# A change to a kernel

A Trainium2 kernel in Tile. Each change is traced through the code before it is run; then its result is given, and at the end why.

## The inputs

The reference program's inputs, by name, type and shape:

~~~text
x: float32 [8, 2048, 64]
adj: float32 [2048, 2048]
L0_gnn_H: float32 [2048, 64]
L0_gnn_W: float32 [64, 64]
L0_gnn_W_ind: float32 [64, 64]
L0_gnn_a_node: float32 [64]
L0_gnn_a_gn: float32 [64]
L0_gnn_a_ge: float32 [64]
L0_gnn_fcW: float32 [64, 128]
L0_gnn_fcb: float32 [128]
L0_gnn_av: float32 [128]
L1_gnn_W: float32 [64, 64]
L1_gnn_a: float32 [128, 1]
L2_gnn_intervention_value: float32 [1, 64]
L2_gnn_W1: float32 [64, 128]
L2_gnn_b1: float32 [64]
L2_gnn_W2: float32 [64, 64]
L2_gnn_b2: float32 [64]
L3_gnn_embedding: float32 [2048, 16]
L3_gnn_weight: float32 [16, 3, 64, 64]
L3_gnn_bias: float32 [16, 64]
~~~

## The kernel

This version passes the check below. Parts that the changes do not touch are left out, as marked.

~~~python
from contextlib import ExitStack
import concourse.bass as bass
import concourse.tile as tile
from concourse import mybir
from concourse._compat import with_exitstack
from concourse.masks import make_identity
FP = mybir.dt.float32
FR = mybir.dt.float32r
AF = mybir.ActivationFunctionType
OP = mybir.AluOpType
AX = mybir.AxisListType
PSUM = bass.MemoryType.PSUM
DRAM = bass.MemoryType.DRAM
P = 128
B, N, F = 8, 2048, 64
E = 64
NP = B // 2
NT = N // P
CW = 512
NCW = N // CW
NEG = -1e30
EPS = 1e-5
def half(b2):
    return slice(b2 * 64, (b2 + 1) * 64)
# ... lines 25 to 32 left out
):
# ... lines 34 to 62 left out
    def from_half(pool, col, name):
        ws = []
        for b2 in range(2):
# ... lines 66 to 68 left out
            ws.append(w)
        return ws
    def layer_norm_relu(dst, src, ps, sb, c, tags=("lnc", "lnq")):
# ... lines 72 to 92 left out
    for p in range(NP):
# ... lines 94 to 96 left out
        x.append(xp)
    with ExitStack() as l0:
        w0 = l0.enter_context(tc.tile_pool(name="w0", bufs=1))
        W = block_diag(w0, t["L0_gnn_W"], "W")
# ... lines 101 to 116 left out
        for b2 in range(2):
# ... lines 118 to 120 left out
            fcW.append(w)
# ... lines 122 to 128 left out
            dup.append(d)
            sel.append(s)
# ... lines 131 to 135 left out
            Avp.append(ap)
            Avn.append(an)
# ... lines 138 to 165 left out
                    at = sp.tile([P, 4, CW], FP, tag="at", name="at")
# ... lines 167 to 187 left out
        with ExitStack() as s0:
            cp = s0.enter_context(tc.tile_pool(name="agg_c", bufs=1))
# ... lines 190 to 195 left out
            negH = cp.tile([P, NT, E], FP, name="negH")
            nc.sync.dma_start(out=negH, in_=t["L0_gnn_H"].rearrange("(t p) e -> p t e", p=P))
            nc.vector.tensor_scalar(negH, negH, 0.0, NEG, op0=OP.is_le, op1=OP.mult)
            for p in range(NP):
# ... lines 200 to 222 left out
                for b2 in range(2):
                    for j in range(2):
                        e0 = b2 * E + j * 32
# ... lines 226 to 238 left out
            th = cp.tile([P, 2, 256], FP, name="th_e")
            nc.scalar.activation(th, pf, AF.Tanh, bias=fcb)
            pse = ps.tile([P, 2, B, 32], FP, tag="ps", name="pse")
            mm(pse.rearrange("p j b e -> p (j b e)"), Av, th.rearrange("p j x -> p (j x)"), start=True, stop=True)
            se = cp.tile([P, B, E], FP, name="se")
            for j in range(2):
                nc.vector.tensor_copy(se[:, :, j * 32 : (j + 1) * 32], pse[:, j])
            for i in range(NT):
                co = sb.tile([P, B, E], FP, tag="co", name="co", bufs=3)
                st = sb.tile([P, B], FP, tag="st", name="st", bufs=6)
                nc.vector.tensor_tensor(co, se, negH[:, i : i + 1, :].to_broadcast([P, B, E]), op=OP.add)
                nc.vector.tensor_reduce(st, co, AX.X, OP.max)
                nc.vector.tensor_tensor(co, co, st[:, :, None].to_broadcast([P, B, E]), op=OP.subtract)
# ... lines 252 to 255 left out
                nc.vector.tensor_tensor(co, co, st[:, :, None].to_broadcast([P, B, E]), op=OP.mult)
# ... lines 257 to 262 left out
        with ExitStack() as s0:
            HW = N // 2
# ... lines 265 to 268 left out
            def mix(b, ep, pick, h2, hg):
                th = sb.tile([P, HW], FP, tag="th", name="th", bufs=3)
                hd = sb.tile([P, HW], FP, tag="hd", name="hd", bufs=3)
                nc.scalar.activation(th, hg, AF.Tanh, bias=AE[:, b, ep : ep + 1], scale=0.5)
                nc.scalar.activation(hd, h2, AF.Identity, bias=AGm[:, b, ep : ep + 1], scale=0.5)
                nc.vector.scalar_tensor_tensor(hd, th, 1.0, hd, op0=OP.add, op1=OP.mult)
                nc.vector.tensor_scalar(th, hd, AG[:, b, ep : ep + 1], 0.0, op0=OP.add, op1=OP.min)
                return b, ep, pick, th, hd
# ... lines 277 to 281 left out
            def add(p, c0, acc, b, ep, pick, th, hd):
# ... lines 283 to 286 left out
                nc.scalar.activation(th, th, AF.Exp)
                nc.vector.scalar_tensor_tensor(hd, hd, AG1[:, b, ep : ep + 1], th, op0=OP.add, op1=OP.max)
# ... lines 289 to 294 left out
            def scores(f):
# ... lines 296 to 298 left out
                th = sb.tile([P, 2, CW], FP, tag="th", name="th_s", bufs=3)
                nc.scalar.activation(th, pf, AF.Tanh, bias=fcb)
                return th
# ... lines 302 to 341 left out
    with ExitStack() as l1:
        w1 = l1.enter_context(tc.tile_pool(name="w1", bufs=1))
        W = block_diag(w1, t["L1_gnn_W"], "W1")
# ... lines 345 to 369 left out
        with ExitStack() as s0:
# ... lines 371 to 412 left out
            for ig in range(NCW):
                negs = []
                for k in range(4):
# ... lines 416 to 419 left out
                    negs.append(neg)
# ... lines 421 to 435 left out
    w2 = ctx.enter_context(tc.tile_pool(name="w2", bufs=1))
    aT = []
    for m in range(NT):
        a = w2.tile([P, N], FP, name=f"aT{m}")
        (nc.sync if m % 2 else nc.scalar).dma_start(out=a, in_=t["adjT"][m * P : (m + 1) * P, :])
        aT.append(a)
# ... lines 442 to 448 left out
    W3 = w2.tile([P, K3, D3 * F], FP, name="W3")
    for h in range(2):
        nc.sync.dma_start(out=W3[half(h)], in_=t["L3_gnn_weight"])
    emb = w2.tile([P, NT, D3], FP, name="emb")
    nc.sync.dma_start(out=emb, in_=t["L3_gnn_embedding"].rearrange("(t p) d -> p t d", p=P))
    bias3 = w2.tile([P, NT, F], FP, name="bias3")
    with ExitStack() as s0:
        sb = s0.enter_context(tc.tile_pool(name="b3_sb", bufs=1))
# ... lines 457 to 467 left out
    sb = ctx.enter_context(tc.tile_pool(name="p_sb", bufs=2))
# ... lines 469 to 474 left out
    for p in range(NP):
# ... lines 476 to 484 left out
        for step in range(3):
            last = step == 2
# ... lines 487 to 518 left out
        for c in range(NCW):
# ... lines 520 to 523 left out
            for k in range(4):
# ... lines 525 to 528 left out
                for h in range(2):
                    u = ps.tile([P, D3, F], FP, tag="u", name="u")
                    uf = u.rearrange("p d o -> p (d o)")
                    for kk, src in enumerate((z[:, ns], y1[:, ns], y2[:, k * P : (k + 1) * P])):
                        for w in range(2):
                            mm(
                                uf[:, cols(w)], src[half(h), :], W3[half(h), kk, cols(w)],
# ... lines 536 to 538 left out
                    nc.vector.tensor_tensor(pr, u, emb[:, i, :, None].to_broadcast([P, D3, F]), op=OP.mult)
# ... lines 540 to 548 left out
LT, LN = 18, 114
HN = N // 2
# ... lines 551 to 559 left out
class Kit:
# ... lines 561 to 583 left out
    def adj_rows(self, m, s):
        return self.t["adjT"][m * P : (m + 1) * P, s].bitcast(FR)
# ... lines 586 to 598 left out
    def layer1_loads(self, pool):
        t = self.t
        W = self.block_diag(pool, t["L1_gnn_W"], "W1f", "wd")
        WT = self.block_diag(pool, t["L1_gnn_WT"], "W1Tf", "wt")
# ... lines 603 to 669 left out
def layer0(kit, hn, x1_dram, open_early, late_tile, between):
# ... lines 671 to 687 left out
    lst = sP.enter_context(tc.tile_pool(name="list", bufs=1, reuse_waits="tile"))
    Mraw = lst.tile([P, LT, 2, E], FP, tag="Q", name="Mraw")[:, 0 : NT // 2].rearrange("p t h e -> p (t h) e")
    slot = lst.tile([P, SLOTS], FP, name="slot")
    mid = lst.tile([P, LT], FP, name="mid")
    width = lst.tile([P, LT], FP, name="width")
    tab = lst.tile([P, B, F], FR, name="tab")
    ntab = lst.tile([P, B, F], FR, name="ntab")
    etab = lst.tile([P, 2 * B], FR, name="etab")
    rden = lst.tile([P, LT, B], FP, name="rden")
    ident_r = lst.tile([P, P], FR, name="ident_r")
# ... lines 698 to 701 left out
    def features(i):
        hi = lst.tile([P, B * F + 2 * B], FR, tag="hhi", name="hhi", bufs=3)
        lo = lst.tile([P, B * F + 2 * B], FR, tag="hlo", name="hlo", bufs=3)
        queue = InOrder(tc, nc.gpsimd) if i < 2 else nc.gpsimd
        queue.dma_start(out=hi[0:LN], in_=hi_dram[of(i)].bitcast(FR))
        queue.dma_start(out=lo[0:LN], in_=lo_dram[of(i)].bitcast(FR))
        return hi, lo
    tiles = [{} for i in range(LT)]
    def nodes(i, sT, tmp):
        tiles[i]["sT"] = sT
        one = nc.scalar.activation(tmp[0:LN], slot[0:LN], AF.Abs, bias=mid[0:LN, i : i + 1])
        two = nc.gpsimd.tensor_scalar(sT[0:LN], tmp[0:LN], width[0:LN, i : i + 1], None, op0=OP.is_lt)
        if i:
            tc.keep_in_program_order(one)
            tc.keep_in_program_order(two)
    def first_nodes():
        nodes(0, lst.tile([P, SLOTS], FR, tag="hlo", name="sT0", bufs=3), lst.tile([P, SLOTS], FP, tag="hhi", name="tmp0", bufs=3))
    with ExitStack() as sA:
        ypool = sA.enter_context(tc.tile_pool(name="yf", bufs=1, reuse_waits="tile"))
        M = ypool.tile([P, NT, 2, E], FR, name="M")
        MT = ypool.tile([2 * E, N], FR, name="MT")
# ... lines 723 to 726 left out
        Y = [ypool.tile([P, NT, NP, P], FR, name=f"Y{k}") for k in range(2)]
        small = sA.enter_context(tc.tile_pool(name="small_w", bufs=1, reuse_waits="tile"))
# ... lines 729 to 731 left out
        def loads():
            W = kit.block_diag(small, t["L0_gnn_W"], "W0f", "wd")
            WT = kit.block_diag(small, t["L0_gnn_WT"], "W0Tf", "wt")
# ... lines 735 to 738 left out
        def weights(ps, W, WT):
            S.dma_start(out=a_ge, in_=t["L0_gnn_a_ge"].rearrange("f o -> o f").to_broadcast([P, F]))
            S.dma_start(out=fcb, in_=t["L0_gnn_fcb"])
            S.dma_start(out=av, in_=t["L0_gnn_av"])
            for b2 in range(2):
                S.dma_start(out=fcW[half(b2), :], in_=t["L0_gnn_fcW"])
            V.tensor_copy(Wx[:, 0:P], W)
            pw = ps.tile([P, 4], FP, tag="ph", name="pw", bufs=2)
            mm(pw, WT, a2, start=True, stop=True)
            V.tensor_copy(Wx[:, P : P + 4], pw)
        def listing(ps):
            held = {}
            def slots():
                tmp = lst.tile([P, SLOTS], mybir.dt.int32, tag="hhi", name="iota_i", bufs=3)
                G.iota(tmp, pattern=[[1, SLOTS]], base=0, channel_multiplier=0)
                V.tensor_copy(slot, tmp)
                tri = held["tri"] = lst.tile([P, P], FR, tag="hlo", name="tri", bufs=3)
                ti = lst.tile([P, P], mybir.dt.int32, tag="hlo", name="iota_t", bufs=3)
# ... lines 757 to 759 left out
                small = held["small"] = lst.tile([P, 5, LT], FP, tag="hlo", name="small", bufs=3)
                held["rank"] = []
            G3 = LT // 3
            def ranks(g):
                pr = ps.tile([P, G3, E], FP, tag="ph", name="pr", bufs=2)
                for k in range(G3):
                    mm(pr[0:LN, k, :], MT[0:E, of(G3 * g + k)], held["tri"][0:E, 0:E], start=True, stop=True)
                rank = lst.tile([P, G3, E], FP, tag="hhi", name="rank", bufs=3)
                held["rank"].append(rank)
                nc.vector.tensor_copy(rank[0:LN], pr[0:LN])
                nc.vector.tensor_copy(held["small"][0:LN, 0, G3 * g : G3 * g + G3], rank[0:LN, :, E - 1])
# ... lines 771 to 776 left out
            def numbers(g):
# ... lines 778 to 780 left out
                pr = ps.tile([P, G3, E], FP, tag="ph", name="pm", bufs=2)
                for k in range(G3):
                    mm(pr[0:LN, k, :], MT[0:E, of(G3 * g + k)], ident_r[0:E, 0:E], start=True, stop=True)
                nc.vector.tensor_tensor(rank, rank, first[:, :, None].to_broadcast([LN, G3, E]), op=OP.add)
# ... lines 785 to 787 left out
            def widths():
                deg, first, past, lo = (held["small"][0:LN, k] for k in range(4))
# ... lines 790 to 794 left out
                nc.vector.tensor_scalar(lo, past, SLOTS + 0.5, None, op0=OP.is_gt)
                nc.vector.tensor_reduce(bad[0:LN, 1:2], lo, AX.X, OP.max)
                nc.vector.tensor_reduce(bad[0:E, 2:3], MT[0:E].bitcast(FP), AX.X, OP.max)
                nc.vector.tensor_scalar(bad[0:E, 2:3], bad[0:E, 2:3], 0.5, None, op0=OP.is_lt)
            return [slots] + [lambda g=g: ranks(g) for g in range(3)] + [firsts] + [lambda g=g: numbers(g) for g in range(3)] + [widths]
        sp = sA.enter_context(tc.tile_pool(name="streamf", bufs=5, reuse_waits="tile"))
        dsp = sA.enter_context(tc.tile_pool(name="degrees", bufs=2, reuse_waits="tile"))
        aps = sA.enter_context(tc.tile_pool(name="a_ps", bufs=1, space=PSUM, reuse_waits="tile"))
        ones_r = ypool.tile([P, P], FR, name="ones_r")
        for h in range(2):
            nc.vector.tensor_copy(ones_r[:, half(h)], ones)
        degs = dsp.tile([P, 2, CW], FR, tag="ds", name="ds")[:, 0, :].bitcast(FP)
        accs = lambda: [aps.tile([P, CW], FP, tag=f"acc{p}", name=f"acc{p}") for p in range(NP)]
        def rows_of(c, g):
            at = sp.tile([P, 2, CW], FR, tag="at", name="at")
            nc.gpsimd.dma_start(
                out=at,
                in_=t["adjT"][g * 2 * P : (g + 1) * 2 * P, cols(c)].bitcast(FR).rearrange("(k p) n -> p k n", p=P),
            )
            return at
        with ExitStack() as s1:
            sb = s1.enter_context(tc.tile_pool(name="nf_sb", bufs=2, reuse_waits="tile"))
            ps = s1.enter_context(tc.tile_pool(name="nf_ps", bufs=2, space=PSUM, reuse_waits="tile"))
            bw = lst.tile([P, B * F + 2 * B], FP, tag="hlo", name="bw", bufs=3)[0:16, 0:P]
            eT, pbs, bs = [], accs(), []
            for c in range(NCW):
                if c < 3:
                    eT.append(lst.tile([P, B * F + 2 * B], FP, tag="hhi", name="eT", bufs=3)[0:16, 0:CW])
                    bs.append(sb.tile([P, CW], FP, tag="bs", name="bs", bufs=3))
                else:
                    eT.append(lst.tile([P, B * F + 2 * B], FP, tag="hlo", name="eT", bufs=3)[0:16, 0:CW])
                    bs.append(lst.tile([P, B * F + 2 * B], FP, tag="hlo", name="bs", bufs=3)[:, 0:CW])
# ... lines 827 to 873 left out
                        kit.mm(acc[p], Y[h][:, m, p, :], at[m // 2][:, m % 2, :], start=m + h == 0, stop=m == NT - 1 and h == 1)
                kit.mm(deg0, ones_r, at[m // 2][:, m % 2, :], start=m == 0, stop=m == NT - 1)
            kit.use_ln_exp()
            load(0)
            for h in range(2):
                A.dma_start(out=bw[:, half(h)], in_=t["L3_gnn_bias"])
            for c in range(NCW):
                (A if c > 1 else S).dma_start(out=eT[c], in_=t["embT"][:, cols(c)])
            for i in range(1, 4):
                load(i)
            for g in range(2):
                at[g] = rows_of(0, g)
            kit.strict = True
            for j in range(NT + 5):
                on = lambda k: 0 <= j - k < NT
                for c in {1: (0, 1), 3: (2,), 4: (3,)}.get(j, ()):
                    biases(c)
                if j == 5:
                    acc = accs()
                if 9 <= j < 9 + NCW:
                    S.dma_start(out=kit.bias_dram[:, cols(j - 9)], in_=bs[j - 9])
                if 1 <= j < 4:
                    at[j + 1] = rows_of(0, j + 1)
                if 0 < j and j + 3 < NT:
                    load(j + 3)
                if j == 6:
                    first = loads()
                for lag, step in (
                    (0, sums), (0, centred), (1, squares), (1, sums2), (3, maps), (4, halves),
                    (1, scales), (1, scaled), (2, turns), (2, turned), (5, spread),
                ):
                    if on(lag):
                        step(j - lag)
                    if j in (1, 2, 4, 5) and step is squares:
                        c = j - 1 - j // 4
                        A.activation(bs[c], pbs[c], AF.Copy)
                m = j - 5
                if m > 0 and m % 2 and m // 2 + 5 < NT // 2:
                    at[m // 2 + 5] = rows_of(0, m // 2 + 5)
            kit.strict = False
            V.tensor_copy(degs, deg0)
            S.dma_start(out=Mraw, in_=t["L0_gnn_H"].rearrange("(t p) e -> p t e", p=P))
            for h in range(2):
                G.dma_start(out=MT[half(h)], in_=t["HT"].bitcast(FR))
        with ExitStack() as s1:
            sb = s1.enter_context(tc.tile_pool(name="e_sb", bufs=2, reuse_waits="tile"))
            ps = s1.enter_context(tc.tile_pool(name="e_ps", bufs=1, space=PSUM, reuse_waits="tile"))
            BF_ = B * F
            pg = ps.tile([P, B, F], FP, tag="pg", name="pg")
            pd = ps.tile([P, B], FP, tag="pd", name="pd")
            units = []
            his, loaded = [], []
            for k in range(2):
                his.append([sb.tile([P, BF_ + 2 * B], FR, name=f"{v}{k}", bufs=1) for v in ("hi", "lo")])
                for v in his[k]:
                    nc.vector.memset(v[:, BF_ + B :].bitcast(FP), 0.0)
            def industry(c, own):
                for _ in range(2):
                    units.pop(0)()
                acc, ds = accs(), dsp.tile([P, 2, CW], FR, tag="ds", name="ds")
                rdeg, ahead = None, rows_of(c, 0)
                for g in range(NT // 2):
                    at = ahead
                    if g + 1 < NT // 2:
                        ahead = rows_of(c, g + 1)
                        V.tensor_tensor(ds, (ds if g else at).bitcast(FP), ahead.bitcast(FP), op=OP.add)
                    else:
                        rdeg = degrees(c, ds)
                    for k in range(2):
                        m = 2 * g + k
                        for p in range(NP):
                            for h in range(2):
                                mm(acc[p], Y[h][:, m, p, :], at[:, k, :], start=m + h == 0, stop=m == NT - 1 and h == 1)
                        for _ in range(2 - k):
                            if units:
                                units.pop(0)()
                            if own:
                                own.pop(0)()
                return out_of(c, acc, rdeg)
            def inverse(c, deg):
                rdeg = sb.tile([P, CW], FP, tag="rdeg", name="rdeg", bufs=1)
                nc.vector.tensor_scalar(rdeg, deg, 1.0, None, op0=OP.max)
                nc.scalar.activation(rdeg, rdeg, AF.Ln, scale=2.0)
                nc.scalar.activation(rdeg, rdeg, AF.Exp, scale=-1.0)
                nc.vector.tensor_reduce(bad[:, 3 + c : 4 + c], deg, AX.X, OP.min)
                nc.vector.tensor_scalar(bad[:, 3 + c : 4 + c], bad[:, 3 + c : 4 + c], 0.5, None, op0=OP.is_lt)
                return rdeg
            def degrees(c, ds):
                deg = ps.tile([P, CW], FP, tag="ph", name="deg", bufs=2)
                for k in range(2):
                    tc.keep_in_program_order(mm(deg, ones_r, ds[:, k, :], start=k == 0, stop=k == 1))
                return inverse(c, deg)
            def out_of(c, acc, rdeg):
                ev = [sb.tile([P, CW], FP, tag="ev", name="ev", bufs=4) for p in range(NP)]
                store = lambda p: nc.sync.dma_start(out=ind_dram[p, :, cols(c)], in_=ev[p])
                late = {"rdeg": rdeg}
                for p in range(NP):
                    if p % 2:
                        nc.scalar.copy(ev[p], acc[p])
                    elif rdeg is None:
                        nc.vector.tensor_copy(ev[p], acc[p])
                    else:
                        nc.vector.tensor_mul(ev[p], acc[p], rdeg)
                        store(p)
                def shares(p):
                    (nc.gpsimd if c == NCW - 1 else nc.vector).tensor_mul(ev[p], ev[p], late["rdeg"])
                    store(p)
                if rdeg is None:
                    first = [lambda: late.update(rdeg=inverse(c, degs))]
                    return first + [lambda p=p: shares(p) for p in range(NP)]
                return [lambda p=p: shares(p) for p in (1, 3)]
            def members(i):
                held = []
                def begin():
                    hi, lo = his[i % 2]
                    es = sb.tile([P, B], FP, tag="es", name="es")
                    hs = sb.tile([P, B, F], FP, tag="hs", name="hs", bufs=1)
                    held.extend((hi, lo, es, hs))
                    part(0)
                def part(j):
                    hi, lo, es, hs = held
                    ph = ps.tile([P, 2, P + 4], FP, tag="ph", name="ph", bufs=2)
                    for q in range(2):
                        mm(ph[:, q, :], hn[2 * j + q][:, i * P : (i + 1) * P], Wx, start=True, stop=True)
                    fs, sc = ph[:, :, 0:P], ph[:, :, P + 2 : P + 4]
                    for a, o, w, f in ((fs, 4 * j * F, 2 * F, 0.5), (sc, BF_ + 4 * j, 2, 1.0)):
                        h_, l_ = (v[:, o : o + 2 * w].rearrange("p (q w) -> p q w", q=2) for v in (hi, lo))
                        nc.scalar.activation(h_, a, AF.Copy, scale=f)
                        nc.vector.scalar_tensor_tensor(l_, a, f, h_.bitcast(FP), op0=OP.mult, op1=OP.subtract)
                    e4 = es[:, 4 * j : 4 * j + 4].rearrange("p (q b) -> p q b", q=2)
                    sn = ph[:, :, P : P + 2]
                    nc.vector.tensor_scalar(e4, sn, 0.2, None, op0=OP.mult)
                    nc.vector.tensor_tensor(e4, sn, e4, op=OP.max)
                    nc.scalar.activation(e4, e4, AF.Exp)
                    nc.vector.tensor_tensor(
                        hs[:, 4 * j : 4 * j + 4, :].rearrange("p (q b) f -> p q b f", q=2),
                        fs.rearrange("p q (b f) -> p q b f", b=2),
# ... lines 1011 to 1017 stand in the diff
                        held[3] = two
                        nc.sync.dma_start(out=hi_dram[i * P : (i + 1) * P, :], in_=hi.bitcast(FP))
                        nc.sync.dma_start(out=lo_dram[i * P : (i + 1) * P, :], in_=lo.bitcast(FP))
                def end():
                    hi, lo, es, hs = held
                    M2 = M[:, i].rearrange("p h e -> p (h e)")
                    for k, part in enumerate(hs):
                        mm(
                            pg.rearrange("p b f -> p (b f)"), M2, part,
                            start=i == 0 and k == 0, stop=i == NT - 1 and k == 1,
                        )
                    mm(pd, M2.bitcast(FP), es, start=i == 0, stop=i == NT - 1)
                return begin, lambda: part(1), end
            kept = {}
            def table_1():
                rd = sb.tile([P, B], FP, name="rd", bufs=1)
                nc.vector.tensor_scalar_max(rd, pd, 1e-30)
                nc.vector.reciprocal(rd, rd)
                nc.vector.tensor_tensor(agg, pg, rd[:, :, None].to_broadcast([P, B, F]), op=OP.mult)
                t1 = sb.tile([P, B, F], FP, tag="hs", bufs=1, name="t1")
                for v, f, d in ((ntab, -0.5, 0.0), (tab, 1.0, 1.0)):
                    nc.vector.tensor_scalar(t1, agg, f, d, op0=OP.mult, op1=OP.add)
                    nc.scalar.copy(v, t1)
                    nc.vector.tensor_tensor(v[half(1)], t1[half(1)], v[half(1)].bitcast(FP), op=OP.subtract)
                t2 = sb.tile([P, B, F], FP, tag="hs", bufs=1, name="t2")
                nc.vector.tensor_scalar(t2, agg, 0.0, None, op0=OP.min)
                nc.scalar.activation(t2, t2, AF.Exp)
                nc.vector.scalar_tensor_tensor(t2, t2, -1.0, agg, op0=OP.add, op1=OP.max)
                kept["t2"] = t2.rearrange("p b f -> p (b f)")
            def table_2():
                ea = kept["ea"] = sb.tile([P, 2 * B], FP, name="ea", bufs=1)
                heT = kept["heT"] = sb.tile([P, NP, E], FP, name="heT", bufs=1)
                pt = ps.tile([P, NP, E], FP, tag="ph", name="pt", bufs=2)
                for p in range(NP):
                    nc.tensor.transpose(pt[:, p, :], kept["t2"][0:E, p * P : (p + 1) * P], ident[0:E, 0:E])
                nc.vector.tensor_copy(heT, pt)
                t3 = sb.tile([P, B, F], FP, tag="hs", bufs=1, name="t3")
                nc.vector.tensor_tensor(t3, agg, a_ge[:, None, :].to_broadcast([P, B, F]), op=OP.mult)
                nc.vector.tensor_reduce(ea[:, 0:B], t3, AX.X, OP.add)
            def table_3():
                V.tensor_scalar(Av, ones, av, None, op0=OP.mult)
                heT = kept["heT"]
                pf = [ps.tile([P, NP * E], FP, tag=f"p{'gd'[b2]}", name=f"pf{b2}") for b2 in range(2)]
                for b2 in range(2):
                    mm(pf[b2], fcW[half(b2), :], heT[half(b2)].rearrange("p q e -> p (q e)"), start=True, stop=True)
                kept["th"] = []
                for b2 in range(2):
                    th = sb.tile([P, NP, 2, E], FP, tag="ev", name="the", bufs=4)
                    for h in range(2):
                        nc.scalar.activation(
                            th[:, :, h, :], pf[b2].rearrange("p (q e) -> p q e", q=NP), AF.Tanh, bias=fcb
                        )
                    kept["th"].append(th)
            def table_4():
                ea = kept["ea"]
                ps_e = ps.tile([P, B], FP, tag="ph", name="ps_e", bufs=2)
                for b in range(B):
                    th = kept["th"][b % 2][:, b // 2]
                    mm(ps_e[:, b : b + 1], th.rearrange("p h e -> p (h e)"), av, start=True, stop=True)
                kit.use_ln_exp()
                nc.scalar.activation(ea[:, B : 2 * B], ps_e, AF.Exp)
                nc.scalar.copy(etab, ea)
                nc.vector.tensor_tensor(etab[half(1)], ea[half(1)], etab[half(1)].bitcast(FP), op=OP.subtract)
            def table_5(part):
                if part == 0:
                    kept["pn"] = ps.tile([P, LT, B], FP, tag="pd", name="pn")
                pn = kept["pn"]
                for i in range(3 * part, 3 * part + 3):
                    mm(pn[0:LN, i, :], MT[:, of(i)], etab[:, B:], start=True, stop=True)
                if 3 * part + 3 < LT:
                    return
                nc.vector.tensor_scalar_max(rden[0:LN], pn[0:LN], 1e-30)
                nc.vector.reciprocal(rden[0:LN], rden[0:LN])
            def marks():
                V.tensor_scalar(M, Mraw[:, :, None, :].to_broadcast([P, NT, 2, E]), 0.0, None, op0=OP.is_gt)
                V.tensor_scalar(MT, MT.bitcast(FP), 0.0, None, op0=OP.is_gt)
            marks()
            Q = lst.tile([P, LT, 2, E], FR, tag="Q", name="Q")
            weights(ps, *first)
            kit.sync = nc.sync
            held = {}
            def loads_1():
                kit.sync = S
                held[1] = kit.layer1_loads(small)
                kit.sync = nc.sync
            def loads_2():
                kit.sync = S
                held[2] = kit.layer2_loads(small)
                kit.sync = nc.sync
            last, rest = None, listing(ps)
            rest[3:3] = [loads_2]
            rest[1:1] = [loads_1]
            rest += [lambda: kit.layer1_weights(ps, *held[1]), lambda: kit.layer2_weights(small, ps, held[2])]
            for i in range(NT):
                begin_, part_, end_ = members(i)
                units += [begin_, part_] + ([last] if last else [])
                if i % 4 and rest:
                    units.append(rest.pop(0))
                last = end_
            units += rest
            units += [lambda: loaded.append(features(0)), last, lambda: loaded.append(features(1)), table_1]
# ... lines 1119 to 1127 left out
    with ExitStack() as s0:
        hot = s0.enter_context(tc.tile_pool(name="s_hot", bufs=2, reuse_waits="tile"))
        sb = s0.enter_context(tc.tile_pool(name="s_sb", bufs=2, reuse_waits="tile"))
# ... lines 1131 to 1135 left out
        def next_nodes(i):
            nodes(
                i, hot.tile([P, SLOTS], FR, tag="sT", name="sT", bufs=3),
# ... lines 1139 to 1144 left out
        def edges(i):
            d = tiles[i]
            d["oT"] = hot.tile([P, SLOTS], FR, tag="oT", name="oT")
# ... lines 1148 to 1157 left out
        def shares(i):
            d = tiles[i]
            d["hi"], d["lo"] = loaded.pop(0)
            d["pm"] = pm = ps.tile([P, NB, 2 * B], FP, tag="px", name="pm", bufs=2)
            for k in range(NB):
                ks = slice(k * P, (k + 1) * P)
                mm(pm[:, k, :], d["sT"][0:LN, ks], d["hi"][0:LN, B * F :], start=True, stop=False)
                mm(pm[:, k, :], d["sT"][0:LN, ks], d["lo"][0:LN, B * F :], start=False, stop=False)
# ... lines 1166 to 1168 left out
            d["be"] = sb.tile([P, NB, B], FP, tag="be", name="be")
# ... lines 1170 to 1173 left out
        held, last = {}, NB * LT
        def pairs_of(j):
# ... lines 1176 to 1178 left out
            mm(flat(pd), d["sT"][0:LN, ks], d["hi"][0:LN, 0 : B * F], start=True, stop=False)
            mm(flat(pd), d["sT"][0:LN, ks], d["lo"][0:LN, 0 : B * F], start=False, stop=False)
# ... lines 1181 to 1191 left out
                mix, tiles[i]["be"][:, k, :, None].to_broadcast([P, B, F]), 1.0, pd, op0=OP.add, op1=OP.mult
# ... lines 1193 to 1230 left out
        for step in (ranks, edges, turn, turned, shares, shared):
            step(0)
        V, A = strict
        kit.strict = True
        for j in range(last + 2 * NB):
# ... lines 1236 to 1267 left out
            if k == 2:
                if there:
                    shares(i + 1)
                if i + 2 < LT:
                    loaded.append(features(i + 2))
# ... lines 1273 to 1292 left out
    with ExitStack() as s0:
        io = s0.enter_context(tc.tile_pool(name="o_io", bufs=1, reuse_waits="tile"))
        sb = s0.enter_context(tc.tile_pool(name="o_sb", bufs=2, reuse_waits="tile"))
# ... lines 1296 to 1298 left out
        def scores(v, f):
# ... lines 1300 to 1304 left out
            th = one.pt.tile([P, HN], FP, tag="pt", name="th_s").rearrange("p (b n) -> p b n", b=2)
            act.activation(th, pf, AF.Tanh, bias=fcb, scale=f)
            return th
# ... lines 1308 to 1319 left out
        def third(i):
            pd = ps.tile([P, CW], FP, tag="pd", name="pd")
            th = ths.pop(i)
            for b2 in range(2):
                mm(pd[half(b2), :], Av, th[:, b2], start=True, stop=True)
# ... lines 1325 to 1341 left out
        for c in range(NCW):
            xs.append(sb.tile([P, CW], FP, tag="x", name="xo", bufs=NCW))
# ... lines 1344 to 1373 left out
class Layer1:
    def __init__(self, kit, x1_dram, aT):
# ... lines 1376 to 1384 left out
        self.pt = self.lasting.enter_context(tc.tile_pool(name="att_pt", bufs=6, side="right", reuse_waits="tile"))
        self.near = near = ExitStack()
        self.R = near.enter_context(tc.tile_pool(name="l1_R", bufs=2, side="right", reuse_waits="tile"))
        self.sb = near.enter_context(tc.tile_pool(name="l1_sb", bufs=2, side="right", reuse_waits="tile"))
        self.ps = l1.enter_context(tc.tile_pool(name="l1_ps", bufs=1, space=PSUM, reuse_waits="tile"))
    def neighbour_steps(self, p):
        kit, sb, ps, Wx = self.kit, self.sb, self.ps, self.kit.W1x
# ... lines 1392 to 1433 left out
    def first_neighbours(self, xs, V, A):
        kit, sb, ps = self.kit, self.sb, self.ps
# ... lines 1436 to 1455 left out
        def maps(c):
            for g in range(2):
# ... lines 1458 to 1462 left out
                out.append((NC4 * c + 2 * g, ph))
# ... lines 1464 to 1485 left out
        def weights():
            A.activation(vd, sc[:, :, 0:2], AF.Exp, scale=0.2)
            A.activation(wd, sc[:, :, 0:2], AF.Exp, scale=0.8)
            A.activation(rs, sc[:, :, 2:4].rearrange("p t b -> p b t"), AF.Exp, scale=-0.8)
# ... lines 1490 to 1496 left out
        def rows(b2):
            for k in range(2):
# ... lines 1499 to 1502 left out
                out.append((b2, k, pb))
# ... lines 1504 to 1507 left out
        def turn():
            pr = ps.tile([2 * NT, P], FP, tag="h", name="pr")
            kit.turn(pr, rs.rearrange("p b t -> p (b t)"))
            out.append(pr)
# ... lines 1512 to 1517 left out
        at = lambda f, *a: lambda: f(*a)
        plan = {"PE": {}, "DVE": {}, "V2": {}, "PE0": {}, "ACT": {}}
        for d, i in ((0, 4), (2, 8)):
            for c in range(d, d + 2):
# ... lines 1522 to 1524 left out
                ):
                    plan[e].setdefault(j, []).append(at(f, c))
                plan["DVE"].setdefault(k + 3, []).append(mapped)
        for e, i, f in (
            ("V2", 12, guess), ("V2", 12, newton), ("DVE", 13, newton), ("DVE", 13, newton), ("DVE", 13, scored),
            ("ACT", 13, weights), ("DVE", 14, weighted), ("DVE", 14, at(scaled, 0)),
# ... lines 1531 to 1533 left out
        ):
            plan[e].setdefault(i, []).append(f)
# ... lines 1536 to 1553 left out
        V.scalar_tensor_tensor(pt, R, w, a.bitcast(FP), op0=OP.max, op1=OP.mult)
        return pt
    def edge(self, m, b2, V):
        one = self.edges(V, self.first[b2], self.now[2][:, m, b2 : b2 + 1], self.aT[m][:, cols(0, HN)])
        self.done.setdefault(m, []).append(one)
    def attend(self, aT, p, hS, vd, wd, hf, between):
        kit, sb, ps = self.kit, self.sb2, self.ps2
        nc, mm = kit.nc, kit.mm
        s = cols(hf, HN)
        R = self.first or [self.scores(p, hf, b2) for b2 in range(2)]
        done, self.done, self.first = self.done, {}, None
        o = ps.tile([P, HN], FP, tag="o", name="o")
        dn = ps.tile([P, CW], FP, tag="dn", name="dn", bufs=1)
        def features(m, pts):
            for k in range(2):
                for q in range(0, P, 32):
                    mm(
                        o[q : q + 32, cols(k)], hS[:, m, q : q + 32], pts[q // F][:, cols(k)],
                        start=m == 0, stop=m == NT - 1, tile_position=(0, q),
                    )
        def sums(m, pts):
            for k in range(2):
                for b2 in range(2):
                    q = 32 * (2 * k + b2)
                    mm(
                        dn[q : q + 32, :], vd[:, m, b2 : b2 + 1].to_broadcast([P, 32]), pts[b2][:, cols(k)],
                        start=m == 0, stop=m == NT - 1, tile_position=(0, q),
                    )
        for m in range(NT):
            pts = done.get(m) or [self.edges(nc.vector, R[b2], wd[:, m, b2 : b2 + 1], aT[m][:, s]) for b2 in range(2)]
            if m and self.scaled:
                self.scaled.pop(0)()
            order = (features, sums)[:: -1 if m % 2 else 1]
            order[0](m, pts)
            between(m)
            order[1](m, pts)
        ds = sb.tile([P, CW], FP, tag="res", name="ds", bufs=1)
        nc.scalar.activation(ds, dn, AF.Ln, bias=kit.tiny)
        nc.scalar.activation(ds, ds, AF.Exp, scale=-1.0)
        rows = self.d_dram[hf]
        nc.gpsimd.dma_start(out=rows, in_=ds.rearrange("(q r) n -> q r n", r=32)[:, 0, :])
        den = sb.tile([P, HN], FP, tag="den", name="den", bufs=1)
        for b2 in range(2):
            nc.gpsimd.dma_start(
                out=den[half(b2), :].rearrange("p (k n) -> p k n", k=2),
                in_=rows.rearrange("(k b) n -> b k n", b=2)[b2 : b2 + 1].to_broadcast([F, 2, CW]),
            )
        def end():
            r = sb.tile([P, HN], FP, tag="res", name="res", bufs=1)
            nc.vector.tensor_mul(r, o, den)
            e = sb.tile([P, HN], FP, tag="den", name="e", bufs=1)
            nc.scalar.activation(e, r, AF.Relu, scale=-1.0)
# ... lines 1606 to 1612 stand in the diff
        self.sb2 = sb = l1.enter_context(tc.tile_pool(name="att_sb", bufs=2, reuse_waits="tile"))
        self.ps2 = l1.enter_context(tc.tile_pool(name="att_ps", bufs=2, space=PSUM, reuse_waits="tile"))
        kit.use_ln_exp()
        kit.strict = True
        ends, now = [], self.now
        for p in range(NP):
            last = p == NP - 1
            if last:
                self.near.close()
                self.R = l1.enter_context(tc.tile_pool(name="l1_late", bufs=2, reuse_waits="tile"))
            steps = following(self.ps, self.pt, self.lasting) if last else self.neighbour_steps(p + 1)
            after = []
            def between(m):
                if m % NT and ends:
                    ends.pop(0)()
                n = (m in LATE) + 2 * (m == 2 * NT - 1) if last else m % 5 in (0, 2, 4)
                for _ in range(n):
                    after.append(next(steps, None))
            for hf in range(2):
                ends = self.attend(aT, p, *now, hf, lambda m: between(hf * NT + m))
            if last:
                ends.pop(0)()
            after.extend(steps)
            now = next((r for r in after if r), None)
        ends.pop()()
        kit.strict = False
        l1.close()
class Weave:
    def __init__(self):
        self.now, self.chains = 0.0, []
    def start(self, chain):
        self.chains.append([self.now + next(chain), chain])
    def step(self, c):
        d = next(c[1], None)
        if d is None:
            self.chains.remove(c)
        else:
            c[0] = self.now + d
    def passed(self, us):
        self.now += us
        for c in list(self.chains):
            if c[0] <= self.now:
                self.step(c)
    def until(self, there):
        while not there():
            c = min(self.chains, key=lambda c: c[0])
            self.now = max(self.now, c[0])
            self.step(c)
LATE = (4, 7, 9, 12, 14, 17, 19, 22)
class Layers23:
# ... lines 1663 to 1667 left out
    def parts(self):
        both = self.part.tile([P, 2, 4, P], FR, tag="pt", name="parts")
        return [both[:, h] for h in range(2)]
    def front(self, ps):
# ... lines 1672 to 1679 left out
        for d in (0, 2):
            two = []
            for c in range(d, d + 2):
# ... lines 1683 to 1685 left out
                two.append(kit.norm_steps(v[:, cols(c)], xs.pop(c), mean, var, xc, v[:, cols(c)]))
                next(two[-1])
# ... lines 1688 to 1691 left out
            for c in range(d, d + 2):
                next(two[c - d])
# ... lines 1694 to 1697 left out
        for c in range(NCW):
# ... lines 1699 to 1702 left out
            hi, lo = self.parts()
            nc.scalar.copy(hi, py)
            nc.vector.tensor_tensor(lo, py, hi.bitcast(FP), op=OP.subtract)
            self.y.append((hi, lo))
# ... lines 1707 to 1709 left out
def layers23(self, aT):
# ... lines 1711 to 1718 left out
    w2 = ctx.enter_context(tc.tile_pool(name="w2f", bufs=1, reuse_waits="tile"))
    sb = ctx.enter_context(tc.tile_pool(name="f_sb", bufs=2, reuse_waits="tile"))
# ... lines 1721 to 1723 left out
    def raw(n):
        got = []
        while todo and len(got) < n:
# ... lines 1727 to 1729 left out
            got.append((a, 7 + NCW * m + h))
        return got
    def check(got):
        for a, k in got:
            one = nc.vector.scalar_tensor_tensor(
# ... lines 1735 to 1737 left out
    def parts(lent):
        if lent:
            return [sb.tile([P, 4, P], FR, tag=lent[0], name=n, bufs=lent[1]) for n in ("hi", "lo")]
        return self.parts()
    LENT = (None, None, ("fold", 2), ("pr", 3))
    def moved(v, c, W, bias, lent=None):
        py = ps.tile([P, 4, P], FP, tag="tp", name="py")
# ... lines 1745 to 1748 left out
    def in_parts(py, bias=None, lent=None):
        hi, lo = parts(lent)
# ... lines 1751 to 1754 left out
        nc.scalar.copy(hi, py)
        nc.vector.tensor_tensor(lo, py, hi.bitcast(FP), op=OP.subtract)
        return hi, lo
    def turned(v, c, lent=None):
# ... lines 1759 to 1762 left out
        hi, lo = parts(lent)
        nc.scalar.copy(hi, tp)
        nc.vector.tensor_tensor(lo, tp, hi.bitcast(FP), op=OP.subtract)
        return hi, lo
# ... lines 1767 to 1800 left out
        return dst
    def chunk_of(src, c):
        return load(fin.tile([P, CW], FP, tag="x", name="xp"), src, c)
    def maps(y, *chunks):
        for c in chunks:
            y[c] = moved(v, c, W1e, None)
    def enter(c, xp):
        yield 0.2
        vn = fin.tile([P, CW], FP, tag="ca", name="vn")
        normed(xp, "u0", vn, v[:, cols(c)])
        yield 7.0
        back(vn, v[:, cols(c)], "u1")
        if c == 0:
            nc.vector.tensor_copy(v[:, 0:1], ivc)
    def enter_last(xp, vn, q):
        yield 0.6
        normed(xp, "u0", vn, q)
    def map_last(y):
        yield 1.4
        maps(y, LAST)
    def carry(c, step, yn):
        yield 1.9 if c % 2 else 1.4
        yn[c] = moved(v, c, Wxc if c % 2 else Wec, cb, None if step else LENT[c])
    def leave(p, c, xp, yn):
        yield 1.8 if c == LAST else 2.3
        pv = ps.tile([P, CW], FP, tag="tp", name="pv")
        mm(pv, W2, v[:, cols(c)], start=True, stop=True)
        nc.vector.scalar_tensor_tensor(xp, pv, b2c, xp, op0=OP.add, op1=OP.add)
        bq = load(sb.tile([P, CW], FP, tag="pr", name="bq", bufs=3), kit.bias_dram, c)
        yield 1.8
        vn = fin.tile([P, CW], FP, tag="ca", name="vn")
        normed(xp, "u0" if c > 1 else "acc", vn, v[:, cols(c)])
        hi, lo = parts(LENT[c])
        flat = lambda a: a.rearrange("p k n -> p (k n)")
        nc.scalar.copy(flat(hi), vn)
        nc.vector.tensor_tensor(flat(lo), vn, flat(hi).bitcast(FP), op=OP.subtract)
        yn[c] = hi, lo
        nc.gpsimd.tensor_add(bq, bq, xp)
        nc.sync.dma_start(out=x3_dram[p, :, cols(c)], in_=bq)
        yield 7.0
        back(vn, v[:, cols(c)], "u1" if c > 1 else "acc")
    def again(y1, c, yn):
        yield 1.4
        yn[c] = turned(y1, c)
    kit.strict = True
    y = self.y
    W3 = w2.tile([P, K3, D3 * F], FP, name="W3f")
    emb = w2.tile([P, NT, D3], FP, name="embf")
    Wxc = w2.tile([P, P], FP, name="Wxc")
# ... lines 1850 to 1869 stand in the diff
                acc = accs[c if step else 0]
                if step < 2:
                    got = raw(2)
                else:
                    xp = chunk_of(x2_dram[p], c)
                if step == 0:
                    mm(acc, W1v, v[:, cols(c)], start=True, stop=False)
                    weave.passed(0.93)
                    spread(acc, y, c, False, every)
                elif c == 0:
                    spread(acc, y, c, True, range(0, 8))
                    quarters(accs, Wvc)
                    spread(acc, y, c, False, range(8, NT))
                else:
                    spread(acc, y, c, False, every)
                b = b1c if step else b1
                if step < 2 and c % 2:
                    for h in range(2):
                        nc.scalar.activation(v[half(1 - h), cols(c)], acc[half(h)], AF.Relu, bias=b[half(h)])
                else:
                    nc.scalar.activation(v[:, cols(c)], acc, AF.Relu, bias=b)
# ... lines 1891 to 1896 stand in the diff
        two = [ps.tile([P, CW], FP, tag="acc", name="acc") for c in range(2)]
        for ms in (range(0, 8), range(8, 12), range(12, NT)):
            for c in range(2):
                spread(two[c], y, c, 0 in ms, ms)
                if NT - 1 in ms:
                    nc.scalar.copy(y1[:, cols(c)], two[c])
                    weave.start(again(y1, c, yn))
        for c in range(2, NCW):
            acc = ps.tile([P, CW], FP, tag="acc", name="acc")
            spread(acc, y, c, True, every)
            nc.scalar.copy(y1[:, cols(c)], acc)
            weave.start(again(y1, c, yn))
        xn = None
        for c in range(NCW):
            xr = chunk_of(x3_dram[p], c)
            acc = ps.tile([P, CW], FP, tag="acc", name="acc")
            if xn is not None:
                if c > 1:
                    maps(after, c - 2)
                weave.start(enter(c - 1, xn))
                if c == LAST:
                    weave.start(enter_last(xl, y1[:, cols(2)], y1[:, cols(1)]))
            spread(acc, yn, c, True, every)
            y2 = fin.tile([P, CW], FP, tag="ca", name="y2")
            nc.scalar.copy(y2, acc)
            if c < LAST and p + 1 < NP:
                xn = chunk_of(x2_dram[p + 1], c)
                if c == LAST - 1:
                    xl = load(y1[:, cols(0)], x2_dram[p + 1], LAST)
            for k in range(4):
                i = 4 * c + k
                ns, ks = slice(i * P, (i + 1) * P), slice(k * P, (k + 1) * P)
                pr = []
                for w in range(2):
                    u = [ps.tile([P, 8, F], FP, tag=f"u{h}", name=f"u{h}") for h in range(2)]
                    for kk, src in enumerate((v[:, ns], y1[:, ns], y2[:, ks])):
                        for h in range(2):
                            mm(
                                u[h].rearrange("p d o -> p (d o)"), src[half(h), :], W3[half(h), kk, cols(w)],
                                start=kk == 0, stop=kk == 2,
                            )
                    for h in range(2):
                        a = sb.tile([P, 8, F], FP, tag="pr", name="pr", bufs=3)
                        nc.vector.tensor_tensor(
                            a, u[h], emb[:, i, 8 * w : 8 * w + 8, None].to_broadcast([P, 8, F]), op=OP.mult
                        )
                        if w:
                            nc.vector.tensor_add(pr[h], pr[h], a)
                        else:
                            pr.append(a)
# ... lines 1947 to 1970 left out
):
# ... lines 1972 to 1974 left out
    with ExitStack() as s:
# ... lines 1976 to 1986 left out
        def early():
            high = s.enter_context(tc.tile_pool(name="adj_f", bufs=1, side="right", reuse_waits="tile"))
            return lambda m: m < NT - NP and load(m, high.tile([P, N], FR, name=f"aT{m}"))
        def late_tile(p):
            load(NT - NP + p, low.tile([P, N], FR, tag=f"hn{p}", name=f"aTl{p}"), InOrder(tc, nc.gpsimd))
        def between(_):
            ahead.append(Layer1(kit, x1, aT))
# ... lines 1994 to 1996 left out
        def following(ps, part, ctx):
            later.append(Layers23(kit, x1, x3, out, part, ctx))
# ... lines 1999 to 2008 left out
def layout(inputs):
    import numpy as np
    a = {k: np.asarray(v) for k, v in inputs.items()}
    g = {
# ... lines 2013 to 2019 left out
        "embT": a["L3_gnn_embedding"].T,
# ... lines 2021 to 2024 left out
        "L3_gnn_weight": a["L3_gnn_weight"].transpose(2, 1, 0, 3).reshape(F, 3, 16 * F),
    }
    for k in ("L0_gnn_H", "L0_gnn_W", "L0_gnn_W_ind", "L0_gnn_fcW", "L1_gnn_W", "L1_gnn_a", "L3_gnn_embedding", "L3_gnn_bias"):
# ... lines 2028 to 2044 left out
~~~

## The check

Each version is built for the chip and then run in the instruction-level simulator with its race detector on. The run must end, and the outputs must be finite and agree with the reference within bounds. A version can fail by a data race, a semaphore race, a deadlock, NaN or inf, wrong values, a read of memory that it has not written, or a refusal by the build. The simulator fills memory that was never written with NaN and refuses most reads of bytes that still belong to an earlier tile. Tile gives a tile its slot at its first write; tiles of one tag take their slots in the order in which the code first writes them, while other ready work may be reordered; a deadlock over slots is found when the kernel is built.

## Change 1, to the kernel above

~~~diff
--- before.py
+++ after.py
@@ -923,8 +923,8 @@
             pd = ps.tile([P, B], FP, tag="pd", name="pd")
             units = []
             his, loaded = [], []
-            for k in range(2):
-                his.append([sb.tile([P, BF_ + 2 * B], FR, name=f"{v}{k}", bufs=1) for v in ("hi", "lo")])
+            for k in range(3):
+                his.append([lst.tile([P, BF_ + 2 * B], FR, tag="h" + v, name=f"{v}{k}", bufs=3) for v in ("hi", "lo")])
                 for v in his[k]:
                     nc.vector.memset(v[:, BF_ + B :].bitcast(FP), 0.0)
             def industry(c, own):
@@ -985,7 +985,7 @@
             def members(i):
                 held = []
                 def begin():
-                    hi, lo = his[i % 2]
+                    hi, lo = his[i % 3]
                     es = sb.tile([P, B], FP, tag="es", name="es")
                     hs = sb.tile([P, B, F], FP, tag="hs", name="hs", bufs=1)
                     held.extend((hi, lo, es, hs))
@@ -1011,7 +1011,7 @@
                         e4[:, :, :, None].to_broadcast([P, 2, 2, F]), op=OP.mult,
                     )
                     if j == 1:
-                        two = sb.tile([P, CW], FR, tag="ev", name="hsh", bufs=4), sb.tile([P, CW], FR, tag="hsl", name="hsl")
+                        two = sb.tile([P, CW], FR, tag="hsh", name="hsh"), sb.tile([P, CW], FR, tag="hsl", name="hsl")
                         hf = hs.rearrange("p b f -> p (b f)")
                         nc.scalar.activation(two[0], hf, AF.Copy)
                         nc.vector.tensor_sub(two[1], hf, two[0].bitcast(FP))
@@ -1606,7 +1606,7 @@
             nc.scalar.activation(e, e, AF.Exp, scale=-1.0)
             nc.vector.scalar_tensor_tensor(e, e, -1.0, r, op0=OP.add, op1=OP.max)
             nc.gpsimd.dma_start(out=self.x1_dram[p, :, s], in_=e, accum_op=OP.add)
-        return [lambda: None, lambda: None, end]
+        return [lambda: None] * 4 + [end]
     def run(self, aT, following):
         kit, l1 = self.kit, self.l1
         tc, nc = kit.tc, kit.nc
@@ -1850,20 +1850,16 @@
     nc.vector.memset(Wxc, 0.0)
     for h in range(2):
         nc.vector.tensor_copy(Wxc[half(h), half(1 - h)], Wec[half(h), half(h)])
-    def weights(step):
-        if step == 1:
-            for h in range(2):
-                nc.sync.dma_start(out=W3[half(h)], in_=t["L3_gnn_weight"])
-            nc.sync.dma_start(out=emb, in_=t["L3_gnn_embedding"].rearrange("(t p) d -> p t d", p=P))
-            return
+    for h in range(2):
+        nc.sync.dma_start(out=W3[half(h)], in_=t["L3_gnn_weight"])
+    nc.sync.dma_start(out=emb, in_=t["L3_gnn_embedding"].rearrange("(t p) d -> p t d", p=P))
+    def weights():
         nc.vector.tensor_sub(W3[:, 0, :], W3[:, 0, :], W3[:, 2, :])
         nc.vector.tensor_scalar(W3[:, 2, :], W3[:, 2, :], 2.0, None, op0=OP.mult)
     every = range(NT)
     for p in range(NP):
         for step in range(3):
             yn = [None] * NCW
-            if p == 0 and step:
-                weights(step)
             for c in range(NCW):
                 if step == 0 or c == 0:
                     accs = [ps.tile([P, CW], FP, tag=k, name="acc") for k in ("acc", "acc", "u0", "u1")[: 4 if step else 1]]
@@ -1891,6 +1887,8 @@
                 if step < 2:
                     check(got)
                 weave.start(carry(c, step, yn) if step < 2 else leave(p, c, xp, yn))
+                if p == 0 and step == 2 and c == 1:
+                    weights()
             y = yn
         y1 = sb.tile([P, N], FP, tag="y1", name="y1", bufs=1)
         yn, after = [None] * NCW, [None] * NCW
~~~

### Trace

1. Hunks in order.
   - `his`: four `sb` tiles with `bufs=1` become six `lst` tiles, tags `"hhi"` and `"hlo"`, `bufs=3`, each [P, 528] fp32-sized, or 2112 bytes per partition.
   - `begin`: the index changes from `i % 2` to `i % 3`.
   - `two[0]`: leaves tag `ev` (4 slots) for its own tag `hsh` in `sb`, default `bufs=2`.
   - `attend`: returns four no-ops and then `end`, instead of two no-ops and `end`.
   - `layers23`: the W3 and emb loads move ahead of the loops. `weights()` takes no argument and is called at p=0, step=2, c=1.

2. Names and shapes of `his`. `"h" + v` gives exactly `hhi` and `hlo`. `BF_ + 2 * B` is 528, the width used by `eT`, `bw` and `features`, so these tiles do not enlarge the slots. In `sb`, 4 × 2112 = 8448 bytes leave and two `hsh` slots add 4096. The pool shrinks, so no space question arises here.

3. Tiles before `his` on these tags. On `hhi`: eT[0], eT[1], eT[2]. On `hlo`: bw, eT[3], bs[3]. All belong to the earlier `s1` block. Their last printed reader is `S.dma_start(out=kit.bias_dram[:, cols(j - 9)], in_=bs[j - 9])`, and the parts that read eT and bw are `biases(c)`, left out. No printed line gives them a use after that block, so the six memsets can claim all six slots. The memset covers columns 520 to 527, the same padding as before, now in three pairs.

4. How long do hi0..hi2 and lo0..lo2 hold their slots? They are created once, not per member. With NT=16, `his[i % 3]` is used as follows: pair 0 by members 0, 3, ..., 15; pair 1 by 1, 4, ..., 13; pair 2 by 2, 5, ..., 14. Each use writes through `nc.scalar.activation(h_, ...)` and `scalar_tensor_tensor(l_, ...)`, then reads through the DMAs to `hi_dram` and `lo_dram`. A tile is released only after all its accessors. The earliest release on either tag therefore follows member 13's DMA.

5. Who else first-writes tiles of these tags before that? `slots()` takes `iota_i` on `hhi`, then `tri`, `iota_t` and `small` on `hlo`. `ranks(g)` takes `rank` on `hhi`. All have `bufs=3`. When do they run? `rest` starts as [slots, ranks0, ranks1, ranks2, firsts, ...]. After `rest[3:3] = [loads_2]` and `rest[1:1] = [loads_1]` it is [slots, loads_1, ranks0, ranks1, loads_2, ranks2, ...]. One entry is appended when `i % 4` is nonzero: slots at i=1, loads_1 at i=2, ranks0 at i=3, ranks1 at i=5, loads_2 at i=6, ranks2 at i=7. `units.pop(0)()` executes them in that order, so `slots` runs right after member 0's `end` and long before member 13.

6. Slot count at that point: `hlo` has three slots, held by lo0, lo1 and lo2, and `iota_t` is the fourth live tile, with `tri`, first written from it, behind it. `hhi` has three slots, held by hi0, hi1 and hi2, and `iota_i` is the fourth. Neither can be first-written until member 13 has finished. Could the scheduler simply postpone the listing work and run members 2 to 13 first? That needs those members to be independent of it.

7. Test of that independence. `ranks(0)` does `pr = ps.tile([P, G3, E], FP, tag="ph", name="pr", bufs=2)` and writes it by `mm(pr[0:LN, k, :], MT[...], held["tri"][0:E, 0:E], ...)`. That matmul reads `tri`, so it needs `tri` to own a slot. Member 4's `part(0)` follows in the list and takes `ph = ps.tile([P, 2, P + 4], FP, tag="ph", name="ph", bufs=2)`. Tiles of one tag are first written in code order, so member 4's `ph` cannot precede `pr`. Members 5 to 15 stand behind it on the same tag.

8. The ring closes: `tri` waits for the release of one of lo0, lo1 and lo2. The earliest of those needs member 13's write to lo1. That write reads member 13's `ph`. That `ph` comes after `pr` in tag order. `pr` needs `tri`. No timing opens it. A second ring passes through `rank` on `hhi`: `rank` is behind `iota_i`, which needs a hi slot, and with `rank` unable to evacuate `pr`, one of two `ph` slots also stays held. In the version before, `his` lived in `sb` and the listing had both tags to itself during this phase.

9. Does `V` being possibly in program order matter? Its definition is left out. The ring in step 8 uses only slot order and data dependences, so it stands either way.

10. `hsh`: `two[0]` is written by the activation, read by `tensor_sub` and, through `held[3] = two`, by the `pg` matmuls in `end`. Member i's `end` is queued after member i+1's `part(1)`, so two pairs are live. Two slots on each of `hsh` and `hsl` cover exactly that, since member i+2's first write comes after `end` of i in the list.

11. `attend`: each later half offers 15 pops (`if m % NT and ends`), and five entries are used at m=1..5. `end` then reads `o` at m=5, while the next half's `o` sits in the second slot of tag `o`; the half after that starts later. `res` and `den` (`bufs=1`) are next written after m=15. At the tail, `if last: ends.pop(0)()` removes one no-op, and `ends.pop()()` takes the final element, which is still `end`. The count holds.

12. `weights()`: the W3 DMAs write both halves before `tensor_sub` and the doubling `tensor_scalar`, each issued once at p=0, step 2. The first printed reader of W3 after `weights()` is the `u` matmul after the step loop, and emb is read there too. Tile tracks these as ordinary write-read pairs, so values are unchanged.

13. Weighing: hunks 3 to 5 trace clean. The first two exhaust `hhi` and `hlo` with tiles living to members 13 to 15, while the listing between them needs a fourth slot and gates `ph`. This holds on every schedule and should be met at build time, before any value is computed. The forecast is a deadlock over slots.

Verdict before the run: it deadlocks (chance of passing: 4 in 100).

### Result

The version deadlocked.

~~~text
DeadlockException: Deadlock detected!
Tile iota_i_991 (needed by I-992, InstIota from kernel.py::558) is waiting for a slot of tag 'hhi' of pool 'list' (bufs=3); all of that tag's slots are held by hi0_849, hi1_853, hi2_857.
Tile at_1463 (needed by I-1464, InstDMACopy from kernel.py::810) is waiting for a slot of tag 'at' (without tag= or offset=, a tile's tag is its name) of pool 'streamf' (bufs=5); all of that tag's slots are held by at_1140, at_1192, at_1244, at_1398, at_1400.
Tile acc0_1393 (needed by I-1403, InstMatmult from kernel.py::946) is waiting for a slot of tag 'acc0' (without tag= or offset=, a tile's tag is its name) of pool 'a_ps' (bufs=1); all of that tag's slots are held by acc0_911.
Tile acc1_1394 (needed by I-1405, InstMatmult from kernel.py::946) is waiting for a slot of tag 'acc1' (without tag= or offset=, a tile's tag is its name) of pool 'a_ps' (bufs=1); all of that tag's slots are held by acc1_912.
Tile acc2_1395 (needed by I-1407, InstMatmult from kernel.py::946) is waiting for a slot of tag 'acc2' (without tag= or offset=, a tile's tag is its name) of pool 'a_ps' (bufs=1); all of that tag's slots are held by acc2_913.
Tile acc3_1396 (needed by I-1409, InstMatmult from kernel.py::946) is waiting for a slot of tag 'acc3' (without tag= or offset=, a tile's tag is its name) of pool 'a_ps' (bufs=1); all of that tag's slots are held by acc3_914.
If the tiles on a line above must be live at the same time, raise bufs= for their tag or give some of them another tag.
  line 2039, in kernel: with tile.TileContext(nc) as tc:
~~~

## Why change 1 failed

Another version passed the same check. Against the failing version:

~~~diff
--- before.py
+++ after.py
@@ -923,8 +923,8 @@
             pd = ps.tile([P, B], FP, tag="pd", name="pd")
             units = []
             his, loaded = [], []
-            for k in range(3):
-                his.append([lst.tile([P, BF_ + 2 * B], FR, tag="h" + v, name=f"{v}{k}", bufs=3) for v in ("hi", "lo")])
+            for k in range(2):
+                his.append([sb.tile([P, BF_ + 2 * B], FR, name=f"{v}{k}", bufs=1) for v in ("hi", "lo")])
                 for v in his[k]:
                     nc.vector.memset(v[:, BF_ + B :].bitcast(FP), 0.0)
             def industry(c, own):
@@ -964,7 +964,7 @@
                     tc.keep_in_program_order(mm(deg, ones_r, ds[:, k, :], start=k == 0, stop=k == 1))
                 return inverse(c, deg)
             def out_of(c, acc, rdeg):
-                ev = [sb.tile([P, CW], FP, tag="ev", name="ev", bufs=4) for p in range(NP)]
+                ev = [sb.tile([P, CW], FP, tag="ev", name="ev", bufs=5) for p in range(NP)]
                 store = lambda p: nc.sync.dma_start(out=ind_dram[p, :, cols(c)], in_=ev[p])
                 late = {"rdeg": rdeg}
                 for p in range(NP):
@@ -985,7 +985,7 @@
             def members(i):
                 held = []
                 def begin():
-                    hi, lo = his[i % 3]
+                    hi, lo = his[i % 2]
                     es = sb.tile([P, B], FP, tag="es", name="es")
                     hs = sb.tile([P, B, F], FP, tag="hs", name="hs", bufs=1)
                     held.extend((hi, lo, es, hs))
@@ -1011,7 +1011,7 @@
                         e4[:, :, :, None].to_broadcast([P, 2, 2, F]), op=OP.mult,
                     )
                     if j == 1:
-                        two = sb.tile([P, CW], FR, tag="hsh", name="hsh"), sb.tile([P, CW], FR, tag="hsl", name="hsl")
+                        two = sb.tile([P, CW], FR, tag="ev", name="hsh", bufs=5), sb.tile([P, CW], FR, tag="hsl", name="hsl")
                         hf = hs.rearrange("p b f -> p (b f)")
                         nc.scalar.activation(two[0], hf, AF.Copy)
                         nc.vector.tensor_sub(two[1], hf, two[0].bitcast(FP))
@@ -1062,7 +1062,7 @@
                     mm(pf[b2], fcW[half(b2), :], heT[half(b2)].rearrange("p q e -> p (q e)"), start=True, stop=True)
                 kept["th"] = []
                 for b2 in range(2):
-                    th = sb.tile([P, NP, 2, E], FP, tag="ev", name="the", bufs=4)
+                    th = sb.tile([P, NP, 2, E], FP, tag="ev", name="the", bufs=5)
                     for h in range(2):
                         nc.scalar.activation(
                             th[:, :, h, :], pf[b2].rearrange("p (q e) -> p q e", q=NP), AF.Tanh, bias=fcb
~~~

The message first names `iota_i_991`, which waits on tag `hhi` of pool `list` while `hi0_849`, `hi1_853` and `hi2_857` hold all three slots. The change put `his` there with `tag="h" + v` and `bufs=3`, so `hhi` and `hlo` are filled by the memsets before `slots()` asks for `iota_i`, `tri`, `iota_t` and `small`.

These tiles are made once and reused through `his[i % 3]`. Pair 1 serves members 1, 4, 7, 10 and 13, pair 2 ends at 14 and pair 0 at 15, so no slot is free before member 13.

`slots` is queued at i=1 and `ranks(0)` at i=3. The matmuls of `ranks(0)` read `tri`, and their `pr` shares tag `ph` with every member's `ph`. Tiles of one tag are first written in code order, so members 4 to 15 wait behind `pr`, `pr` waits for `tri`, and `tri` waits for member 13. This rest of the ring is likely, since the message does not name `tri` or `ph`. The `at` and `acc0` to `acc3` lines are probably consequences: `out_of` evacuates the accumulators after `degrees`, whose `deg` also has tag `ph`, but the message does not name what holds them up.

The rule comes from the stated slot order and the code. In the passing version, returning `his` to `sb` with two pairs and `i % 2` takes these tiles off `hhi` and `hlo` and so opens the ring. The move of `hsh` back to `ev` with `bufs=5` touches neither `hhi` nor `hlo`, though no run shows the cure without it.

On a chip. The build stops while the instructions are being ordered, so no program exists and nothing reaches a chip.

The trace in hindsight. The forecast was right. Steps 4 to 7 decided it: release only from member 13, `slots` at i=1, `ranks(0)` at i=3, and `pr` ahead of member 4 on tag `ph`. Step 8's second ring is false where it says "one of two `ph` slots also stays held": by step 7 `pr` is unwritten without `tri` and holds no slot, and one held slot of two would not close a ring by itself. The message confirms full `hhi` slots but shows nothing of `hlo`, `tri` or `ph`. Step 3 rested on left-out readers of `eT` and `bw`; the message settles that all three `hhi` slots had passed to `hi0` to `hi2`. Steps 10 to 12 found the other hunks clean; the deadlock does not test them. No second fault was named.

To carry over. When long-lived tiles reused in a loop move onto a shared tag, find each one's last use and count slots against every tile of that tag first written before it. Then check whether that last use sits, through another tag's write order such as `ph`, behind work that needs one of those slots.
